# A change to a kernel

A Trainium2 kernel in raw Bass. Each change is traced through the code before it is run; then its result is given, and at the end why.

## The inputs

The reference program's inputs, by name, type and shape:

~~~text
x: float32 [16, 256, 128]
ctx_1024: float32 [16, 1601, 128]
g_xattn: float32 [2]
g_ffn: float32 [2]
L0_xattn_Wq: float32 [128, 128]
L0_xattn_bq: float32 [128]
L0_xattn_Wk: float32 [128, 128]
L0_xattn_bk: float32 [128]
L0_xattn_Wv: float32 [128, 128]
L0_xattn_bv: float32 [128]
L0_xattn_Wo: float32 [128, 128]
L0_xattn_bo: float32 [128]
L0_ffn_W1: float32 [8, 128, 512]
L0_ffn_b1: float32 [8, 512]
L0_ffn_W2: float32 [8, 512, 128]
L0_ffn_b2: float32 [8, 128]
L0_ffn_Wr: float32 [128, 8]
L0_ffn_br: float32 [8]
L1_xattn_Wq: float32 [128, 128]
L1_xattn_bq: float32 [128]
L1_xattn_Wk: float32 [128, 128]
L1_xattn_bk: float32 [128]
L1_xattn_Wv: float32 [128, 128]
L1_xattn_bv: float32 [128]
L1_xattn_Wo: float32 [128, 128]
L1_xattn_bo: float32 [128]
L1_ffn_W_qkv: float32 [128, 384]
L1_ffn_b_qkv: float32 [384]
L1_ffn_W_gate: float32 [128, 8]
L1_ffn_b_gate: float32 [8]
L1_ffn_W_experts: float32 [8, 128, 128]
L1_ffn_b_experts: float32 [8, 128]
~~~

## The kernel

This version passes the check below. Parts that the changes do not touch are left out, as marked.

~~~python
import numpy as np
import concourse.bass as bass
import concourse.mybir as mybir
from concourse.alu_op_type import AluOpType as ALU
from contextlib import ExitStack
F32 = mybir.dt.float32
BF16 = mybir.dt.bfloat16
U32 = mybir.dt.uint32
I32 = mybir.dt.int32
ACT = mybir.ActivationFunctionType
AX = mybir.AxisListType
B, S, D = 16, 256, 128
NK = 1601
H, HD = 16, 8
P = 128
QT = S // P
G, HG = 4, 4
E, FF = 8, 512
PT = FF // P
TOPK = 32
NC = -(-NK // P)
KC = 24
KCUT = [round(c * NK / KC) for c in range(KC + 1)]
BANK = 512
SCALE = float(1.0 / np.sqrt(HD))
EPS = 1e-5
NEG = -3.0e38
STEEP = 2.0 ** 66
GUARD = 60.0 / SCALE
ROUND = 2.0 ** -21
KPART = (0, 0, 0, 1, 1, 2)
QPART = (0, 1, 2, 0, 1, 0)
NT = len(KPART)
ROWS = NT * HD
ROWX = ROWS + 3
NG = B * G
KB = 4
QBUF = (2, 3)
SLOT = 32
BATCH = G * SLOT
# ... lines 41 to 43 left out
def chunk(n, c):
    return min(P, n - c * P)
def flat(x):
    return x[:, :, :].rearrange("p t d -> p (t d)")
SIGNAL = dict(
# ... lines 49 to 65 left out
ORDER = dict(
# ... lines 67 to 75 left out
RANK = {e: {name: n for n, name in enumerate(names)} for e, names in ORDER.items()}
class Timetable:
    def __init__(self):
        self.steps = {e: [] for e in ORDER}
        self.small = set()
        self.value, self.rings = {}, {}
    def put(self, engine, tick, name, *key):
        self.steps[engine].append((tick, RANK[engine][name], key, name))
        return tick
    def small_tick(self, tick):
        while tick in self.small:
            tick += 1
        self.small.add(tick)
        return tick
    def settle(self):
        for engine, steps in self.steps.items():
            steps.sort(key=lambda s: (s[0], s[1], s[2]))
            total = {}
            for tick, _, key, name in steps:
                if name in SIGNAL:
                    sem, n = SIGNAL[name]
                    total[sem] = total.get(sem, 0) + n
                    assert (name, key) not in self.value, (name, key)
                    self.value[name, key] = total[sem]
    def number(self, engine, ring, names):
        taken = [(name, key) for _, _, key, name in self.steps[engine] if name in names]
        self.rings[ring] = {x: n for n, x in enumerate(taken)}
        return taken
    def after(self, name, *key):
        return self.value[name, key]
    def before(self, name, *key):
        return self.value[name, key] - SIGNAL[name][1]
    def turn(self, ring, name, *key):
        return self.rings[ring][name, key]
def timetable():
    T = Timetable()
    put = T.put
    def norm(kind, b, at):
        put("dve", at, "ln_stats", kind, b)
        put("dve", at + 1, "ln_aggr", kind, b)
        put("pool", at + 1, "ln_pow", kind, b)
        put("dve", at + 3, "ln_scale", kind, b)
        s = T.small_tick(at + 4)
        put("pe", s, "ln_turn", kind, b)
        put("act", s + 1, "ln_copy", kind, b)
        return s + 2
    def split(at, name, *key):
        put("pool", at, "split", name, *key)
        put("sp", at + 2, "split_out", name, *key)
    def rows(l, g, at):
        s = T.small_tick(at)
        put("pe", s, "row_turn", l, g)
        put("act", s + 1, "row_minus", l, g)
        put("pool", s + 2, "shift", l, g)
        put("sp", s + 3, "rows_out", l, g)
        put("sp", s + 5, "rows_in", l, g)
    def weighed(l, g, at):
        put("act", at, "att_copy", l, g)
        s = T.small_tick(at + 1)
        put("pe", s, "u_turn", l, g)
        put("dve", s + 1, "o_norm", l, g)
        return s + 2
    def project(l, b, at):
        s = T.small_tick(at)
        put("pe", s, "o_turn", l, b)
        put("act", s + 1, "o_copy", l, b)
        s = T.small_tick(s + 2)
        put("pe", s, "o_proj", l, b)
        return put("dve", s + 1, "x_add", "01"[l], b) + 1
# ... lines 145 to 151 left out
        at = BATCH * b + PREP0
# ... lines 153 to 164 left out
        at = BATCH * b + PREP1
# ... lines 166 to 174 left out
        at = SLOT * g + SCAN0
        put("sp", at - 10, "q_in", 0, g)
        for hh in range(HG):
# ... lines 178 to 183 left out
        at = SLOT * g + ATT0
# ... lines 185 to 194 left out
        at = project(0, b, done)
# ... lines 196 to 201 left out
        at = s + 2
# ... lines 203 to 216 left out
    for g in range(NG):
        b, j = divmod(g, G)
        at = SLOT * g + SCAN1
        put("sp", at - 10, "q_in", 1, g)
        for hh in range(HG):
# ... lines 222 to 234 left out
        at = SLOT * g + ATT1
        for c in range(0, NC, 2):
            t = at + 3 * (c // 2)
            if c % KB == 0:
                put("sp", t - 5, "k_att", 1, g, c // KB)
            for cc in range(c, min(c + 2, NC)):
                put("pe", t, "s_1", g, cc)
# ... lines 242 to 248 left out
        at = project(1, b, done)
# ... lines 250 to 268 left out
        for jj, at in enumerate((edge, edge + 21, edge + 32, edge + 53)):
            zg = G * b + jj
            put("sp", at - 21, "kq_in", zg)
            for h in range(HG):
                put("pe", at - 18 + h, "z_score", zg, h)
                put("dve", at - 17 + h, "z_max", zg, h)
            rows(2, zg, at - 13)
            for c in range(QT):
                put("pe", at, "s_z", zg, c)
# ... lines 278 to 287 left out
    def __init__(self, engine):
        self.engine, self.known = engine, {}
    def wait_ge(self, sem, value):
        if self.known.get(sem.num, 0) < value:
            self.known[sem.num] = value
            self.engine.wait_ge(sem, value)
class Memory:
    pass
def build(nc, a, out):
    T = timetable()
    after, before, turn = T.after, T.before, T.turn
# ... lines 299 to 301 left out
    DRAIN = dict(w_k="w_k_out", w_v="w_v_out", w_q="w_q_out", u_q="u_q_out", z_qk="z_qk_out", v_w1="v_gelu",
                 z_moe="z_moe_out", c1="c1_out", s_z="exp_z", s_0="exp_0", s_1="exp_1")
    assert [(DRAIN[name], key) for name, key in T.rings["wide"]] == drains
    T.number("pe", "score", ("n0", "z_score"))
    T.number("dve", "score_out", ("n0_max", "z_max"))
    assert [(dict(n0="n0_max", z_score="z_max")[n], k) for n, k in T.rings["score"]] == list(T.rings["score_out"])
    weighings = T.number("pe", "pv", ("pv_z", "pv"))
    T.number("act", "prob", ("exp_z", "exp_0", "exp_1"))
    EXP = {"pv_z": lambda g, c: ("exp_z", (g, c)), "pv": lambda l, g, c: ("exp_%d" % l, (g, c))}
# ... lines 311 to 316 left out
    T.number("pool", "split", ("split",))
    k_atts, ctxs = (T.number("sp", n, (n,)) for n in ("k_att", "ctx_in"))
    smalls = T.number("pe", "small", ("b_o", "ln_turn", "row_turn", "u_turn", "o_turn", "o_proj", "route", "v_w2", "z_v",
                                      "flag"))
    ctx = ExitStack()
    with ctx, nc.allow_non_contiguous_dma(reason="small strided parts of weights and biases"):
        def sb(name, shape, dt=F32):
            return ctx.enter_context(nc.sbuf_tensor(name, shape, dt))
        def psum(name, n):
            return ctx.enter_context(nc.psum_tensor(name, [P, n], F32))
        def dram(name, shape, dt=F32):
            return nc.dram_tensor(name, shape, dt).ap()
# ... lines 329 to 336 left out
        m.b_rows = sb("b_rows", [65, E * D])
        one = [m.ones_rows[32 * n:32 * n + 1, :] for n in range(3)]
        b_2, b_e = m.b_rows[0:1, :], m.b_rows[32:33, :]
        b_o = [m.b_rows[64:65, l * D:(l + 1) * D] for l in range(2)]
        b_v2 = m.b_rows[64:65, 2 * D:3 * D]
        b_route = dict(v=m.b_rows[64:65, 3 * D:3 * D + E], z=m.b_rows[64:65, 3 * D + E:3 * D + 2 * E])
        w_route = dict(v=m.w_r, z=m.w_g)
        m.ctxT = sb("ctxT", [P, NK])
        m.v = [[sb(f"v{l}_{n}", [P, NC, H, HD + 1]) for n in range(2)] for l in range(2)]
        m.v2 = sb("v2", [P, QT, H, HD + 1])
        m.x = [sb(f"x{n}", [P, QT, D]) for n in range(5)]
        m.split = [(sb(f"split_f{n}", [P, BANK]), sb(f"split_b{n}", [P, 3, BANK], BF16)) for n in range(2)]
        m.q = [[sb(f"q{l}_{n}", [64, HG, S], BF16) for n in range(QBUF[l])] for l in range(2)]
        m.k_scan = [[sb(f"k_scan{l}_{n}", [ROWS, NK], BF16) for n in range(2)] for l in range(2)]
        m.k_att = [sb(f"k_att{n}", [64, HG, KB * P], BF16) for n in range(3)]
        m.kq_self = [(sb(f"k_self{n}", [64, HG, S], BF16), sb(f"q_self{n}", [64, HG, S], BF16)) for n in range(2)]
        m.s = [sb(f"s{n}", [P, NK]) for n in range(4)]
        m.cand = [sb(f"cand{n}", [P, KC, 8]) for n in range(2)]
        m.left = sb("left", [P, KC, 8])
        m.top, m.top_again = sb("top", [P, TOPK // 8 - 2, 8]), sb("top_again", [P, TOPK // 8 - 2, 8])
        m.ends = [sb(f"ends{n}", [P, HG * QT, 2, 8]) for n in range(2)]
        m.eighth, m.flag = sb("eighth", [P, 1]), [sb(f"flag{n}", [P, QT]) for n in range(2)]
        m.many, m.size, m.th = sb("many", [1, 1], I32), sb("size", [P, HG * QT]), sb("th", [P, HG * QT])
        m.part = sb("part", [P, HG * QT, 4])
        m.mx = [sb("mx0", [P, HG * QT]), m.th, sb("mx2", [P, HG * QT])]
        minus, res, shift = sb("minus", [72, P]), sb("res", [72, P]), sb("shift", [72, 3, P], BF16)
        m.minus, m.res = ([x[32 * l:32 * l + 8, :] for l in range(3)] for x in (minus, res))
        m.shift = [shift[32 * l:32 * l + 8, :, :] for l in range(3)]
# ... lines 365 to 379 left out
        wide = [psum(f"wide{n}", 2 * BANK) for n in range(2)]
        score = [psum(f"score{n}", BANK) for n in range(2)]
        att, small = psum("att", BANK), psum("small", BANK)
        d.k_stack = [dram(f"k_stack{l}", (B, NT, HD, H, NK), BF16) for l in range(2)]
        d.q_stack = [dram(f"q_stack{l}", (B, NT, HD, H, S), BF16) for l in range(2)]
        d.self_stack = [dram(f"self_stack{n}", (B, NT, HD, H, S), BF16) for n in range(2)]
        d.rows = [dram(f"rows{l}", (B, 3, G, HG * QT, P), BF16) for l in range(3)]
        def semaphore(name):
            return ctx.enter_context(nc.semaphore(name))
        m.sem = {name: semaphore(name) for name in sorted({s for s, _ in SIGNAL.values()})}
        sem = m.sem
        cand_done, ranked, redo = semaphore("cand_done"), semaphore("ranked"), semaphore("redo")
        consts, filled, m.set_up = semaphore("consts_done"), semaphore("ones_filled"), semaphore("zeros_set")
        sem["z_summed"] = semaphore("z_summed")
        prep_in, weights_in = semaphore("prep_weights_in"), semaphore("weights_in")
        x_in = [semaphore(f"x_in{n}") for n in range(5)]
        ctx_in, x_out = semaphore("ctx_in"), semaphore("x_out")
        split_out = [semaphore(f"split_out{n}") for n in range(2)]
        q_in = [[semaphore(f"q{l}_in{n}") for n in range(QBUF[l])] for l in range(2)]
        k_scan_in = [[semaphore(f"k_scan{l}_in{n}") for n in range(2)] for l in range(2)]
        rows_out = [semaphore(f"rows{l}_out") for l in range(3)]
        k_att_in = [semaphore(f"k_att_in{n}") for n in range(3)]
        kq_in = [semaphore(f"kq_self_in{n}") for n in range(2)]
# ... lines 403 to 425 left out
        ALL_PREP, ALL_LOADS = 16 * len(prep_loads), 16 * len(loads)
# ... lines 427 to 446 left out
        def stored(name, key):
            n = turn("split", "split", name, *key)
            return split_out[n % 2], 96 * (n // 2 + 1)
        def scan_tile(g, n):
            return HG * QT * g + n
        STAGES = dict(w=0, v=0, u=1, z=1)
        many_reg = nc.vector.alloc_register("many_reg")
        with nc.Block() as block:
            @block.tensor
            def _(tensor):
                q = Queue(tensor)
                def fill(name, *key):
                    n = turn("wide", name, *key)
                    if n >= 2:
                        q.wait_ge(sem["wide_done"], n - 1)
                    return wide[n % 2]
                def claim(name, *key):
                    n = turn("small", name, *key)
                    if n:
                        drain, of = small_drain(*smalls[n - 1])
                        if drain == "route_best":
                            q.wait_ge(sem["routed"], before(drain, *of) + 1)
                        elif drain == "check":
                            q.wait_ge(sem["checked"], before(drain, *of) + 1)
                        else:
                            q.wait_ge(sem[SIGNAL[drain][0]], after(drain, *of))
                    return small
                def turned(ps, src):
                    for t in range(QT):
                        r = tensor.transpose(ps[:, t * P:(t + 1) * P], src(t), m.ident[:, :])
                    r.then_inc(sem["small_full"], 1)
                q.wait_ge(consts, 1)
                q.wait_ge(sem["u_zero"], 1)
                tensor.matmul(att[:, 0:S], m.u[:, 0:P], m.u[:, :], start=True, stop=True)
                for tick, _, key, name in T.steps["pe"]:
                    if name == "b_o":
# ... lines 483 to 485 left out
                        q.wait_ge(prep_in, ALL_PREP)
                        tensor.matmul(ps[64:65, l * D:(l + 1) * D], m.b_v[:, l:l + 1], m.w_oT[:, l, :],
                                      start=True, stop=True, tile_position=(0, 64)).then_inc(sem["small_full"], 1)
                    elif name == "w_k":
                        l, b, k = key
                        ps, a0, n = fill(name, *key), k * BANK, min(BANK, NK - k * BANK)
                        q.wait_ge(prep_in, ALL_PREP)
                        q.wait_ge(ctx_in, 16 * (turn("ctx_in", "ctx_in", l, b) + 1))
                        tensor.matmul(ps[:, 0:n], m.w_kT[:, l, :], m.ctxT[:, a0:a0 + n],
                                      start=True, stop=True).then_inc(sem["wide_full"], 1)
                    elif name == "w_v":
                        l, b, k = key
                        ps = fill(name, *key)
                        for n, c in enumerate(range(4 * k, min(4 * k + 4, NC))):
                            kc = chunk(NK, c)
                            r = tensor.matmul(ps[0:kc, n * D:(n + 1) * D], m.ctxT[:, c * P:c * P + kc], m.w_vT[:, l, :],
                                              start=True, stop=True)
                        r.then_inc(sem["wide_full"], 1)
                    elif name == "ln_turn":
# ... lines 505 to 508 left out
                    elif name in ("w_q", "u_q", "z_qk"):
# ... lines 510 to 512 left out
                        w = m.w_qkv[:, key[1], :] if kind == "z" else m.w_qT[:, STAGES[kind], :]
                        tensor.matmul(ps[:, 0:S], w, m.xnT[kind][:, :], start=True,
                                      stop=True).then_inc(sem["wide_full"], 1)
                    elif name == "n0":
                        g, hh, n = key
                        i = turn("score", name, *key)
                        if n == 0:
                            kn = HG * g + hh
                            q.wait_ge(k_scan_in[0][kn % 2], 16 * (kn // 2 + 1))
                            q.wait_ge(q_in[0][g % QBUF[0]], 32 * (g // QBUF[0]) + 16)
                        if i >= 2:
                            q.wait_ge(sem["score_max"], i - 1)
                        qt, c = divmod(n, 4)
                        a0, wd = c * BANK, min(BANK, NK - c * BANK)
                        tensor.matmul(score[i % 2][:, 0:wd], m.q[0][g % QBUF[0]][0:ROWS, hh, qt * P:(qt + 1) * P],
                                      m.k_scan[0][(HG * g + hh) % 2][:, a0:a0 + wd],
                                      start=True, stop=True).then_inc(sem["score_full"], 1)
                    elif name == "c1":
                        g, n, c = key
                        hh, qt = divmod(n, QT)
                        ps = fill(name, *key)
                        if qt == 0 and c == 0:
                            kn = HG * g + hh
                            q.wait_ge(k_scan_in[1][kn % 2], 16 * (kn // 2 + 1))
                            q.wait_ge(q_in[1][g % QBUF[1]], 32 * (g // QBUF[1]) + 16)
                        a0, wd = c * 2 * BANK, min(2 * BANK, NK - c * 2 * BANK)
                        for x in range(0, wd, BANK):
                            n0, n1 = x, min(x + BANK, wd)
                            r = tensor.matmul(ps[:, n0:n1], m.q[1][g % QBUF[1]][0:ROWS, hh, qt * P:(qt + 1) * P],
                                              m.k_scan[1][(HG * g + hh) % 2][:, a0 + n0:a0 + n1], start=True, stop=True)
                        r.then_inc(sem["wide_full"], 1)
                    elif name == "row_turn":
                        l, g = key
                        ps = claim(name, *key)
                        if l == 0:
                            q.wait_ge(sem["n0_ready"], after("n0_all", g))
                        elif l == 1:
                            q.wait_ge(sem["least_done"], after("least", g))
                        else:
                            q.wait_ge(sem["score_max"], after("z_max", g, HG - 1))
                        tensor.transpose(ps[0:8, 0:P], m.mx[l][:, :], m.ident[:, :]).then_inc(sem["small_full"], 1)
                    elif name in ("s_0", "s_1"):
                        l, (g, c) = int(name[2]), key
                        kc, kn = chunk(NK, c), turn("k_att", "k_att", l, g, c // KB)
                        rows, landed = m.q[l][g % QBUF[l]], q_in[l][g % QBUF[l]]
                        ps = fill(name, *key)
                        if c % KB == 0:
                            q.wait_ge(k_att_in[kn % 3], 16 * (kn // 3 + 1))
                        if c == 0:
                            q.wait_ge(landed, 32 * (g // QBUF[l] + 1))
                        c0 = c % KB * P
                        for j in range(HG):
                            r = tensor.matmul(ps[0:kc, j * S:(j + 1) * S], m.k_att[kn % 3][0:ROWX, j, c0:c0 + kc],
                                              rows[0:ROWX, j, :], start=(j % 2 == 0), stop=(l == 0),
                                              skip_group_check=True)
                        r.then_inc(sem["wide_full"], 1)
                    elif name == "s_z":
                        g, c = key
                        k_self, q_self = m.kq_self[g % 2]
                        ps = fill(name, *key)
                        if c == 0:
                            q.wait_ge(kq_in[g % 2], 48 * (g // 2 + 1))
                        for j in range(HG):
                            r = tensor.matmul(ps[:, j * S:(j + 1) * S], k_self[0:ROWX, j, c * P:(c + 1) * P],
                                              q_self[0:ROWX, j, :], start=(j % 2 == 0), stop=True, skip_group_check=True)
                        r.then_inc(sem["wide_full"], 1)
                    elif name == "cut_add":
                        g, c = key
                        kc, n = chunk(NK, c), turn("below", "cut", *key)
                        ps = wide[turn("wide", "s_1", *key) % 2]
                        q.wait_ge(sem["cut_done"], n + 1)
                        for x in range(0, HG * S, BANK):
                            r = tensor.matmul(ps[0:kc, x:x + BANK], m.minus_ident[0:kc, 0:kc],
                                              m.below[n % 2][0:kc, x:x + BANK], start=False, stop=True,
                                              skip_group_check=True)
                        r.then_inc(sem["cut_added"], 1)
                    elif name in ("pv", "pv_z"):
                        n = turn("pv", name, *key)
                        if name == "pv":
                            l, g, c = key
                            b, j0 = divmod(g, G)
                            kc, end, v = chunk(NK, c), c == NC - 1, m.v[l][b % 2]
                            q.wait_ge(sem["wide_done"], after("w_v_out", l, b, c // 4))
                            q.wait_ge(sem["wide_done"], after("exp_%d" % l, g, c))
                        else:
                            l, (g, c) = 2, key
                            b, j0 = divmod(g, G)
                            kc, end, v = P, c == QT - 1, m.v2
                            q.wait_ge(sem["turned"], after("z_v_out", b))
                            q.wait_ge(sem["wide_done"], after("exp_z", g, c))
# ... lines 603 to 606 left out
                        for j in range(HG):
                            r = tensor.matmul(att[32 * j:32 * j + HD + 1, 0:S], v[0:kc, c, j0 * HG + j, :],
                                              m.prob[n % 3][0:kc, j * S:(j + 1) * S], start=(c == 0), stop=end,
                                              tile_position=(0, 32 * j), skip_group_check=True)
                        r.then_inc(sem["pv_done"], 1)
                    elif name == "u_turn":
# ... lines 613 to 621 left out
                    elif name == "o_proj":
# ... lines 623 to 626 left out
                        for t in range(QT):
                            tensor.matmul(ps[:, t * D:(t + 1) * D], m.oT[:, t * P:(t + 1) * P], m.w_oT[:, l, :],
                                          start=True, stop=False)
                            r = tensor.matmul(ps[:, t * D:(t + 1) * D], one[2], b_o[l], start=False, stop=True)
                        r.then_inc(sem["small_full"], 1)
                    elif name == "route":
# ... lines 633 to 635 left out
                        for t in range(QT):
                            tensor.matmul(ps[:, t * E:(t + 1) * E], m.xnT[kind][:, t * P:(t + 1) * P], w_route[kind][:, :],
                                          start=True, stop=False)
                            r = tensor.matmul(ps[:, t * E:(t + 1) * E], one[2], b_route[kind], start=False, stop=True)
                        r.then_inc(sem["small_full"], 1)
                    elif name == "v_w1":
                        b, e = key
                        ps = fill(name, *key)
                        for k in range(PT):
                            r = tensor.matmul(ps[:, k * S:(k + 1) * S], m.w_1[:, e, k * P:(k + 1) * P], m.xnT["v"][:, :],
                                              start=True, stop=True)
                        r.then_inc(sem["wide_full"], 1)
                    elif name == "v_w2":
# ... lines 649 to 652 left out
                        for t in range(QT):
                            tensor.matmul(ps[:, t * D:(t + 1) * D], one[0], b_2[:, e * D:(e + 1) * D],
                                          start=True, stop=False)
                            for k in range(PT):
                                r = tensor.matmul(ps[:, t * D:(t + 1) * D], hid[:, k, t * P:(t + 1) * P],
                                                  m.w_2[:, e, k, :], start=False, stop=(k == PT - 1))
                        r.then_inc(sem["small_full"], 1)
                    elif name == "z_v":
# ... lines 661 to 663 left out
                        for t in range(QT):
                            tensor.matmul(ps[:, t * D:(t + 1) * D], m.xnT["z"][:, t * P:(t + 1) * P], m.w_qkv[:, 2, :],
                                          start=True, stop=False)
                            r = tensor.matmul(ps[:, t * D:(t + 1) * D], one[2], b_v2, start=False, stop=True)
                        r.then_inc(sem["small_full"], 1)
                    elif name == "z_moe":
                        b, t = key
                        ps = fill(name, *key)
                        for x in range(0, E * D, BANK):
                            tensor.matmul(ps[:, x:x + BANK], m.xnT["z"][:, t * P:(t + 1) * P], m.w_e[:, x:x + BANK],
                                          start=True, stop=False)
                            r = tensor.matmul(ps[:, x:x + BANK], one[1], b_e[:, x:x + BANK], start=False, stop=True)
                        r.then_inc(sem["wide_full"], 1)
                    elif name == "z_score":
                        g, h = key
                        k_self, q_self = m.kq_self[g % 2]
                        i = turn("score", name, *key)
                        if h == 0:
                            q.wait_ge(kq_in[g % 2], 48 * (g // 2) + 32)
                        if i >= 2:
                            q.wait_ge(sem["score_max"], i - 1)
                        for t in range(QT):
                            r = tensor.matmul(score[i % 2][:, t * S:(t + 1) * S], q_self[0:ROWS, h, t * P:(t + 1) * P],
                                              k_self[0:ROWS, h, :], start=True, stop=True)
                        r.then_inc(sem["score_full"], 1)
                    elif name == "flag":
# ... lines 690 to 692 left out
                        tensor.matmul(ps[0:1, 0:QT], m.ones_col[:, :], m.flag[(HG * g + pair) % 2][:, :],
                                      start=True, stop=True).then_inc(sem["small_full"], 1)
            @block.scalar
            def _(scalar):
                q = Queue(scalar)
                def full(name, *key):
                    n = turn("wide", name, *key)
                    q.wait_ge(sem["wide_full"], n + 1)
                    return wide[n % 2]
                def prob(name, *key):
                    n = turn("prob", name, *key)
                    if n >= 3:
                        q.wait_ge(sem["pv_done"], n - 2)
                    return m.prob[n % 3]
                for tick, _, key, name in T.steps["act"]:
# ... lines 708 to 726 left out
                    elif name == "w_v_out":
                        l, b, k = key
                        cs = range(4 * k, min(4 * k + 4, NC))
                        ps, kc = full("w_v", *key), chunk(NK, cs[-1])
                        q.wait_ge(filled, 4)
                        if b >= 2:
                            q.wait_ge(sem["pv_done"], after("pv", l, G * (b - 2) + G - 1, NC - 1))
# ... lines 734 to 750 left out
                    elif name == "z_v_out":
                        b, = key
                        q.wait_ge(sem["small_full"], after("z_v", b))
                        q.wait_ge(filled, 5)
                        if b:
                            q.wait_ge(sem["pv_done"], after("pv_z", G * b - 1, QT - 1))
# ... lines 757 to 805 left out
                    elif name in ("exp_0", "exp_1", "exp_z"):
# ... lines 807 to 810 left out
                        if name == "exp_1":
                            q.wait_ge(sem["cut_added"], after("cut_add", *key))
                        scalar.activation(pr[0:kc, :], ps[0:kc, :], ACT.Exp, scale=SCALE).then_inc(sem["wide_done"], 1)
                    elif name == "att_copy":
                        l, g = key
# ... lines 816 to 824 left out
            def _(vector):
# ... lines 826 to 882 left out
                for tick, _, key, name in T.steps["dve"]:
# ... lines 884 to 952 left out
                    elif name == "check":
# ... lines 954 to 961 left out
                        with vector.If(vector.snap(many_reg, min_val=0, max_val=P) > 0):
                            vector.sem_clear(redo)
                            steps = 0
                            for n in range(QT):
# ... lines 966 to 968 left out
                                for i in range(TOPK // 8):
# ... lines 970 to 975 left out
                                    vector.wait_ge(redo, steps)
                        vector.nop(nofuse=True).then_inc(sem["checked"], 1)
                    elif name == "least":
                        g, = key
# ... lines 980 to 1103 left out
                    elif name == "z_add":
# ... lines 1105 to 1111 left out
                        for e in range(E):
                            w = r.one[:, t, e:e + 1]
                            if e == 0:
                                i = vector.tensor_scalar(r.acc[:, t, :], y[:, 0:D], w, None, ALU.mult)
                            else:
                                q.wait_ge(sem["z_added"], done + e)
                                i = vector.scalar_tensor_tensor(r.acc[:, t, :], y[:, e * D:(e + 1) * D], w, r.acc[:, t, :],
                                                                ALU.mult, ALU.add)
                            i.then_inc(sem["z_added"], 1)
            @block.gpsimd
            def _(gpsimd):
                q = Queue(gpsimd)
                gpsimd.memset(m.ident[:, :], 0.0).then_inc(m.set_up, 1)
                gpsimd.memset(m.minus_ident[:, :], 0.0).then_inc(m.set_up, 1)
                gpsimd.memset(m.ones_rows[:, :], 1.0)
                gpsimd.memset(m.ones_col[:, :], 1.0)
                gpsimd.memset(m.half[:, :], -0.5).then_inc(m.set_up, 1)
                q.wait_ge(m.set_up, 3)
                gpsimd.affine_select(out=m.minus_ident[:, :], in_=m.minus_ident[:, :], compare_op=ALU.not_equal, fill=-1.0,
                                     base=0, pattern=[[-1, P]], channel_multiplier=1)
                gpsimd.affine_select(out=m.ident[:, :], in_=m.ident[:, :], compare_op=ALU.not_equal, fill=1.0,
                                     base=0, pattern=[[-1, P]], channel_multiplier=1).then_inc(consts, 1)
                for n in range(2):
                    gpsimd.memset(m.v[0][n][:, :, :, :], 1.0).then_inc(filled, 1)
                for n in range(2):
                    gpsimd.memset(m.v[1][n][:, :, :, :], 1.0).then_inc(filled, 1)
                gpsimd.memset(m.v2[:, :, :, :], 1.0).then_inc(filled, 1)
                for k_att in m.k_att:
                    gpsimd.memset(k_att[:, :, :], 1.0).then_inc(filled, 1)
                for k_self, _ in m.kq_self:
                    gpsimd.memset(k_self[:, :, :], 1.0).then_inc(filled, 1)
                for j in range(E):
                    i = gpsimd.memset(m.iota8[:, j:j + 1], float(j))
                i.then_inc(filled, 1)
                done_before = filled, 11
                for tick, _, key, name in T.steps["pool"]:
                    q.wait_ge(*done_before)
                    done_before = sem[SIGNAL[name][0]], after(name, *key)
                    if name == "ln_pow":
                        q.wait_ge(sem["normed"], after("ln_aggr", *key))
                        gpsimd.tensor_tensor(m.rstd[:, :], m.rstd[:, :], m.half[:, :],
                                             ALU.pow).then_inc(sem["pow_done"], 1)
                    elif name == "split":
                        src, of = key[0], key[1:]
                        i, done = turn("split", name, *key), before(name, *key)
                        f, part = m.split[i % 2]
                        n = min(BANK, NK - of[2] * BANK) if src == "w_k" else S
                        q.wait_ge(sem["wide_done"], after(src + "_out", *of))
                        if i >= 2:
                            q.wait_ge(split_out[i % 2], 96 * (i // 2))
                        gpsimd.tensor_copy(part[:, 0, 0:n], f[:, 0:n]).then_inc(sem["split_done"], 1)
                        q.wait_ge(sem["split_done"], done + 1)
                        gpsimd.tensor_tensor(f[:, 0:n], f[:, 0:n], part[:, 0, 0:n],
                                             ALU.subtract).then_inc(sem["split_done"], 1)
                        q.wait_ge(sem["split_done"], done + 2)
                        gpsimd.tensor_copy(part[:, 1, 0:n], f[:, 0:n]).then_inc(sem["split_done"], 1)
                        q.wait_ge(sem["split_done"], done + 3)
                        gpsimd.tensor_tensor(part[:, 2, 0:n], f[:, 0:n], part[:, 1, 0:n],
                                             ALU.subtract).then_inc(sem["split_done"], 1)
                    elif name == "shift":
                        l, g = key
                        done, minus, res, rows = before(name, *key), m.minus[l], m.res[l], m.shift[l]
                        q.wait_ge(sem["turned"], after("row_minus", *key))
                        if g:
                            q.wait_ge(rows_out[l], 16 * g)
                        gpsimd.tensor_copy(rows[:, 0, :], minus[:, :]).then_inc(sem["shift_done"], 1)
                        q.wait_ge(sem["shift_done"], done + 1)
                        gpsimd.tensor_tensor(res[:, :], minus[:, :], rows[:, 0, :],
                                             ALU.subtract).then_inc(sem["shift_done"], 1)
                        q.wait_ge(sem["shift_done"], done + 2)
                        gpsimd.tensor_copy(rows[:, 1, :], res[:, :]).then_inc(sem["shift_done"], 1)
                        q.wait_ge(sem["shift_done"], done + 3)
                        gpsimd.tensor_tensor(rows[:, 2, :], res[:, :], rows[:, 1, :],
                                             ALU.subtract).then_inc(sem["shift_done"], 1)
            @block.sync
            def _(sync):
                q = Queue(sync)
                def load_prep():
                    for dst, src in prep_loads:
                        sync.dma_start(dst, src).then_inc(prep_in, 16)
                def load_weights():
                    for dst, src in loads:
                        sync.dma_start(dst, src).then_inc(weights_in, 16)
                load_prep()
                for tick, _, key, name in T.steps["sp"]:
                    if name == "x_in":
                        b, = key
                        if b >= 5:
                            q.wait_ge(x_out, 16 * (b - 4))
                        sync.dma_start(m.x[b % 5][:, :, :],
                                       a["x"][b, :, :].rearrange("(t p) d -> p t d", p=P)).then_inc(x_in[b % 5], 16)
                    elif name == "ctx_in":
                        l, b = key
                        n = turn("ctx_in", name, *key)
                        if n:
                            q.wait_ge(sem["wide_full"], after("w_v", *ctxs[n - 1][1], 3))
                            q.wait_ge(sem["wide_full"], after("w_k", *ctxs[n - 1][1], 3))
                        sync.dma_start(m.ctxT[:, :], a["ctx_1024"][b, :, :]).then_inc(ctx_in, 16)
                        if n == 0:
                            load_weights()
                    elif name == "split_out":
# ... lines 1213 to 1215 left out
                        a0 = of[2] * BANK if src == "w_k" else 0
                        n = min(BANK, NK - a0) if src == "w_k" else S
                        if src == "w_k":
                            stack, parts = d.k_stack[of[0]][of[1]], KPART
                        elif src == "z_qk":
                            stack, parts = d.self_stack[of[1]][of[0]], (QPART, KPART)[of[1]]
                        else:
                            stack, parts = d.q_stack[STAGES[src[0]]][of[0]], QPART
                        q.wait_ge(sem["split_done"], after("split", *key))
                        for k in range(NT):
                            sync.dma_start(stack[k, :, :, a0:a0 + n].rearrange("j h s -> h j s"),
                                           part[:, parts[k], 0:n]).then_inc(split_out[i % 2], 16)
                    elif name == "q_in":
                        l, g = key
                        b, j = divmod(g, G)
                        q.wait_ge(*stored(*(("w_q", (b,)), ("u_q", (b,)))[l]))
                        if g >= QBUF[l]:
                            q.wait_ge(sem["wide_full"], after("s_%d" % l, g - QBUF[l], NC - 1))
                        sync.dma_start(m.q[l][g % QBUF[l]][0:ROWS, :, :], d.q_stack[l][b, :, :, j * HG:(j + 1) * HG, :]
                                       .rearrange("n j h s -> (n j) h s")).then_inc(q_in[l][g % QBUF[l]], 16)
                    elif name == "k_scan":
                        l, g, hh = key
                        b, kn = g // G, HG * g + hh
                        if kn % H == 0:
                            for k in range(4):
                                q.wait_ge(*stored("w_k", (l, b, k)))
                        if kn >= 2 and l == 0:
                            q.wait_ge(sem["score_full"], after("n0", (kn - 2) // HG, (kn - 2) % HG, 7))
                        elif kn >= 2:
                            q.wait_ge(sem["wide_full"], after("c1", (kn - 2) // HG, (kn - 2) % HG * QT + 1, 1))
                        sync.dma_start(m.k_scan[l][kn % 2][:, :], d.k_stack[l][b, :, :, kn % H, :]
                                       .rearrange("n j s -> (n j) s")).then_inc(k_scan_in[l][kn % 2], 16)
                    elif name == "rows_out":
                        l, g = key
                        q.wait_ge(sem["shift_done"], after("shift", *key))
                        sync.dma_start(d.rows[l][g // G, :, g % G, :, :].rearrange("k a s -> a k s"),
                                       m.shift[l][:, :, :]).then_inc(rows_out[l], 16)
                    elif name == "rows_in":
                        l, g = key
                        if l < 2:
                            dst, landed = m.q[l][g % QBUF[l]], q_in[l][g % QBUF[l]]
                        else:
                            dst, landed = m.kq_self[g % 2][1], kq_in[g % 2]
                        q.wait_ge(rows_out[l], 16 * (g + 1))
                        sync.dma_start(dst[ROWS:ROWX, :, :].rearrange("k h s -> k (h s)"),
                                       d.rows[l][g // G, :, g % G, :, :].rearrange("k a s -> k (a s)")).then_inc(landed, 16)
                    elif name == "k_att":
                        l, g, kb = key
                        b, j = divmod(g, G)
                        n = turn("k_att", name, *key)
                        a0, wd = kb * KB * P, min(KB * P, NK - kb * KB * P)
                        q.wait_ge(filled, 8)
                        for k in range(4):
                            q.wait_ge(*stored("w_k", (l, b, k)))
                        if n >= 3:
                            pl, pg, pb = k_atts[n - 3][1]
                            q.wait_ge(sem["wide_full"], after("s_%d" % pl, pg, min(KB * pb + KB, NC) - 1))
                        sync.dma_start(m.k_att[n % 3][0:ROWS, :, 0:wd], d.k_stack[l][b, :, :, j * HG:(j + 1) * HG, a0:a0 + wd]
                                       .rearrange("n j h s -> (n j) h s")).then_inc(k_att_in[n % 3], 16)
                    elif name == "kq_in":
                        g, = key
                        b, j = divmod(g, G)
                        k_self, q_self = m.kq_self[g % 2]
                        q.wait_ge(filled, 10)
                        for n in range(2):
                            q.wait_ge(*stored("z_qk", (b, n)))
                        if g >= 2:
                            q.wait_ge(sem["wide_full"], after("s_z", g - 2, QT - 1))
                        for n, dst in ((1, k_self), (0, q_self)):
                            sync.dma_start(dst[0:ROWS, :, :], d.self_stack[n][b, :, :, j * HG:(j + 1) * HG, :]
                                           .rearrange("n j h s -> (n j) h s")).then_inc(kq_in[g % 2], 16)
                    elif name == "x_out":
                        b, = key
                        q.wait_ge(sem["x_done"], after("x_add", "z", b))
                        sync.dma_start(out[b, :, :].rearrange("(t p) d -> p t d", p=P), m.x[b % 5][:, :, :]).then_inc(x_out, 16)
                q.wait_ge(x_out, 16 * B)
_OUTS = [((B, S, D), "float32")]
def kernel(**inputs):
# ... lines 1294 to 1299 left out
    for name in inputs:
# ... lines 1301 to 1307 left out
        args[name] = nc.dram_tensor(f"in_{name}_dram", v.shape, _mybir.dt.from_np(v.dtype), kind="ExternalInput").ap()
    outs = [nc.dram_tensor(f"out_{i}_dram", shape, _mybir.dt.from_np(_np.dtype(dtype)), kind="ExternalOutput").ap()
# ... lines 1310 to 1314 left out
~~~

## The check

Each version is built for the chip and then run in the instruction-level simulator with its race detector on. The run must end, and the outputs must be finite and agree with the reference within bounds. A version can fail by a data race, a semaphore race, a deadlock, NaN or inf, wrong values, a read of memory that it has not written, or a refusal by the build. The simulator fills memory that was never written with NaN and refuses most reads of bytes that still belong to an earlier tile. The race detector takes semaphore waits and drains, with what follows from them, as order. Queue order serves between TensorE's matmuls and transposes, except in the row-tile case below; on another engine it does not order a compute instruction's write after an earlier compute instruction's read, whatever the distance. It also counts as data races, when nothing orders them, two engines on one PSUM bank and 32-partition quadrant, reads included; two matmuls from different row tiles of one tiling mode into one bank and quadrant; and two Pool instructions in which different Q7 cores both read or both write the same 16 partitions, the cores being counted from each operand's start partition. A wait on an engine's compute instruction covers its earlier compute instructions. Most reads of SBUF or PSUM bytes last written under another tensor's name are refused, padding included.

## Change 1, to the kernel above

~~~diff
--- before.py
+++ after.py
@@ -346,10 +346,10 @@
         m.v2 = sb("v2", [P, QT, H, HD + 1])
         m.x = [sb(f"x{n}", [P, QT, D]) for n in range(5)]
         m.split = [(sb(f"split_f{n}", [P, BANK]), sb(f"split_b{n}", [P, 3, BANK], BF16)) for n in range(2)]
-        m.q = [[sb(f"q{l}_{n}", [64, HG, S], BF16) for n in range(QBUF[l])] for l in range(2)]
-        m.k_scan = [[sb(f"k_scan{l}_{n}", [ROWS, NK], BF16) for n in range(2)] for l in range(2)]
-        m.k_att = [sb(f"k_att{n}", [64, HG, KB * P], BF16) for n in range(3)]
-        m.kq_self = [(sb(f"k_self{n}", [64, HG, S], BF16), sb(f"q_self{n}", [64, HG, S], BF16)) for n in range(2)]
+        m.q = [[sb(f"q{l}_{n}", [P, HG, S], BF16) for n in range(QBUF[l])] for l in range(2)]
+        m.k_scan = [[sb(f"k_scan{l}_{n}", [P, NK], BF16) for n in range(2)] for l in range(2)]
+        m.k_att = [sb(f"k_att{n}", [P, HG, KB * P], BF16) for n in range(3)]
+        m.kq_self = [(sb(f"k_self{n}", [P, HG, S], BF16), sb(f"q_self{n}", [P, HG, S], BF16)) for n in range(2)]
         m.s = [sb(f"s{n}", [P, NK]) for n in range(4)]
         m.cand = [sb(f"cand{n}", [P, KC, 8]) for n in range(2)]
         m.left = sb("left", [P, KC, 8])
@@ -524,7 +524,7 @@
                             q.wait_ge(sem["score_max"], i - 1)
                         qt, c = divmod(n, 4)
                         a0, wd = c * BANK, min(BANK, NK - c * BANK)
-                        tensor.matmul(score[i % 2][:, 0:wd], m.q[0][g % QBUF[0]][0:ROWS, hh, qt * P:(qt + 1) * P],
+                        tensor.matmul(score[i % 2][:, 0:wd], m.q[0][g % QBUF[0]][:, hh, qt * P:(qt + 1) * P],
                                       m.k_scan[0][(HG * g + hh) % 2][:, a0:a0 + wd],
                                       start=True, stop=True).then_inc(sem["score_full"], 1)
                     elif name == "c1":
@@ -538,7 +538,7 @@
                         a0, wd = c * 2 * BANK, min(2 * BANK, NK - c * 2 * BANK)
                         for x in range(0, wd, BANK):
                             n0, n1 = x, min(x + BANK, wd)
-                            r = tensor.matmul(ps[:, n0:n1], m.q[1][g % QBUF[1]][0:ROWS, hh, qt * P:(qt + 1) * P],
+                            r = tensor.matmul(ps[:, n0:n1], m.q[1][g % QBUF[1]][:, hh, qt * P:(qt + 1) * P],
                                               m.k_scan[1][(HG * g + hh) % 2][:, a0 + n0:a0 + n1], start=True, stop=True)
                         r.then_inc(sem["wide_full"], 1)
                     elif name == "row_turn":
@@ -562,8 +562,8 @@
                             q.wait_ge(landed, 32 * (g // QBUF[l] + 1))
                         c0 = c % KB * P
                         for j in range(HG):
-                            r = tensor.matmul(ps[0:kc, j * S:(j + 1) * S], m.k_att[kn % 3][0:ROWX, j, c0:c0 + kc],
-                                              rows[0:ROWX, j, :], start=(j % 2 == 0), stop=(l == 0),
+                            r = tensor.matmul(ps[0:kc, j * S:(j + 1) * S], m.k_att[kn % 3][:, j, c0:c0 + kc],
+                                              rows[:, j, :], start=(j % 2 == 0), stop=(l == 0),
                                               skip_group_check=True)
                         r.then_inc(sem["wide_full"], 1)
                     elif name == "s_z":
@@ -573,8 +573,8 @@
                         if c == 0:
                             q.wait_ge(kq_in[g % 2], 48 * (g // 2 + 1))
                         for j in range(HG):
-                            r = tensor.matmul(ps[:, j * S:(j + 1) * S], k_self[0:ROWX, j, c * P:(c + 1) * P],
-                                              q_self[0:ROWX, j, :], start=(j % 2 == 0), stop=True, skip_group_check=True)
+                            r = tensor.matmul(ps[:, j * S:(j + 1) * S], k_self[:, j, c * P:(c + 1) * P],
+                                              q_self[:, j, :], start=(j % 2 == 0), stop=True, skip_group_check=True)
                         r.then_inc(sem["wide_full"], 1)
                     elif name == "cut_add":
                         g, c = key
@@ -1121,6 +1121,7 @@
             @block.gpsimd
             def _(gpsimd):
                 q = Queue(gpsimd)
+                m.zeroed = 17
                 gpsimd.memset(m.ident[:, :], 0.0).then_inc(m.set_up, 1)
                 gpsimd.memset(m.minus_ident[:, :], 0.0).then_inc(m.set_up, 1)
                 gpsimd.memset(m.ones_rows[:, :], 1.0)
@@ -1136,14 +1137,22 @@
                 for n in range(2):
                     gpsimd.memset(m.v[1][n][:, :, :, :], 1.0).then_inc(filled, 1)
                 gpsimd.memset(m.v2[:, :, :, :], 1.0).then_inc(filled, 1)
-                for k_att in m.k_att:
-                    gpsimd.memset(k_att[:, :, :], 1.0).then_inc(filled, 1)
-                for k_self, _ in m.kq_self:
-                    gpsimd.memset(k_self[:, :, :], 1.0).then_inc(filled, 1)
+                for blank in (*m.q[0], *m.q[1], *(x for _, x in m.kq_self)):
+                    gpsimd.memset(blank[:, :, :], 0.0).then_inc(filled, 1)
+                for blank in (*m.k_scan[0], *m.k_scan[1]):
+                    gpsimd.memset(blank[:, :], 0.0).then_inc(filled, 1)
+                for blank in (*m.k_att, *(x for x, _ in m.kq_self)):
+                    q.wait_ge(filled, m.zeroed - 1)
+                    gpsimd.memset(blank[64:P, :, :], 0.0)
+                    gpsimd.memset(blank[32:64, :, :], 0.0).then_inc(filled, 1)
+                    q.wait_ge(filled, m.zeroed)
+                    gpsimd.memset(blank[32:ROWX, :, :], 1.0).then_inc(filled, 1)
+                    m.zeroed += 2
+                q.wait_ge(filled, 26)
                 for j in range(E):
                     i = gpsimd.memset(m.iota8[:, j:j + 1], float(j))
                 i.then_inc(filled, 1)
-                done_before = filled, 11
+                done_before = filled, 27
                 for tick, _, key, name in T.steps["pool"]:
                     q.wait_ge(*done_before)
                     done_before = sem[SIGNAL[name][0]], after(name, *key)
@@ -1228,6 +1237,7 @@
                     elif name == "q_in":
                         l, g = key
                         b, j = divmod(g, G)
+                        q.wait_ge(filled, 26)
                         q.wait_ge(*stored(*(("w_q", (b,)), ("u_q", (b,)))[l]))
                         if g >= QBUF[l]:
                             q.wait_ge(sem["wide_full"], after("s_%d" % l, g - QBUF[l], NC - 1))
@@ -1243,7 +1253,7 @@
                             q.wait_ge(sem["score_full"], after("n0", (kn - 2) // HG, (kn - 2) % HG, 7))
                         elif kn >= 2:
                             q.wait_ge(sem["wide_full"], after("c1", (kn - 2) // HG, (kn - 2) % HG * QT + 1, 1))
-                        sync.dma_start(m.k_scan[l][kn % 2][:, :], d.k_stack[l][b, :, :, kn % H, :]
+                        sync.dma_start(m.k_scan[l][kn % 2][0:ROWS, :], d.k_stack[l][b, :, :, kn % H, :]
                                        .rearrange("n j s -> (n j) s")).then_inc(k_scan_in[l][kn % 2], 16)
                     elif name == "rows_out":
                         l, g = key
@@ -1264,7 +1274,7 @@
                         b, j = divmod(g, G)
                         n = turn("k_att", name, *key)
                         a0, wd = kb * KB * P, min(KB * P, NK - kb * KB * P)
-                        q.wait_ge(filled, 8)
+                        q.wait_ge(filled, 26)
                         for k in range(4):
                             q.wait_ge(*stored("w_k", (l, b, k)))
                         if n >= 3:
@@ -1276,7 +1286,7 @@
                         g, = key
                         b, j = divmod(g, G)
                         k_self, q_self = m.kq_self[g % 2]
-                        q.wait_ge(filled, 10)
+                        q.wait_ge(filled, 26)
                         for n in range(2):
                             q.wait_ge(*stored("z_qk", (b, n)))
                         if g >= 2:
~~~

### Trace

1. Hunks in order.
   - Declarations: `m.q` (5 tiles), `m.k_att` (3) and `m.kq_self` (4) go from 64 to `P` partitions, `m.k_scan` (4) from `ROWS` = 48 to `P`. Bytes per partition are unchanged.
   - `n0`, `c1`: the stationary operand takes all 128 partitions of `m.q`, the moving operand all of `m.k_scan`.
   - `s_0`/`s_1`, `s_z`: both operands go from `ROWX` = 51 rows to 128.
   - Pool: the memsets are rewritten, `m.zeroed` counts, and the final `filled` value goes from 11 to 27.
   - Sync: `q_in` gains a wait, `k_scan` writes `[0:ROWS, :]`, and `k_att` and `kq_in` wait for 26 instead of 8 and 10.

2. Space. Does 48 or 64 to 128 partitions cost bytes? An SBUF allocation reserves its free-dimension bytes on all 128 partitions, so per-partition use stays the same. No sum is needed.

3. Operand shapes. `n0`: `m.q[0][..][:, hh, 128 columns]` is [128, 128], and `m.k_scan[0][..][:, a0:a0 + wd]` is [128, wd], with wd = 512, 512, 512, 65. Contraction sizes agree. `s_0`: `k_att[:, j, c0:c0+kc]` is [128, kc], `rows[:, j, :]` is [128, 256]; kc = 128, and 65 at c = 12. Output columns stay within one bank. Legal. `z_score` keeps `0:ROWS` on both sides.

4. Count of `filled` by hand. `m.v[0]`: 1, 2. `m.v[1]`: 3, 4. `m.v2`: 5. First blank loop: 2 + 3 + 2 = 7 tiles, reaching 12. `m.k_scan`: 4 tiles, reaching 16. `m.zeroed` starts at 17.
   - Trip 1 (k_att0): waits 16; `[64:P]` without increment; `[32:64]` gives 17; waits 17; `[32:ROWX]` of ones gives 18; zeroed = 19.
   - Trip 3: waits 20, reaches 21, waits 21, reaches 22.
   - Trip 5 (k_self1): waits 24, reaches 25, waits 25, reaches 26.
   Then `q.wait_ge(filled, 26)`, and iota8 makes 27, equal to `done_before = filled, 27`. Every waited value is produced by earlier instructions of the same queue, so none blocks.

5. Q7 cores. The whole-tile memsets start at partition 0, so core 4 writes 64–79. `blank[64:P]` starts at 64, so core 0 writes 64–79. Do those two meet unordered? Trip 1 waits for 16, the last increment before it, and a wait covers earlier instructions, including the ident and ones memsets. `[64:P]` (cores 0–3 on 64–127) and `[32:64]` (cores 0–1 on 32–63) touch disjoint 16-partition groups. `[32:ROWX]` puts core 0 on 32–47 and core 1 on 48–50, the same mapping as `[32:64]`, and is behind the wait for 17 anyway, which orders the overwrite of zeros by ones. Iota8, starting at partition 0, follows the wait for 26. The Trainium skill's GPSIMD page says consecutive Pool instructions are no barrier between the cores; here the waits supply the order.

6. Contents of `k_att` and `k_self`. Rows 64–127 and 51–63 are zero, 48–50 ones, and 32–47 ones until the DMA writes `[0:ROWS]`. Rows 0–31 are never memset; are they read unwritten? The `k_att` DMA writes rows 0–47 for columns `0:wd`; at kb = 3, wd = 1601 − 1536 = 65, and `s_0` at c = 12 reads exactly columns 0–64. `k_self` is written over all 256 columns. All 128 rows that are read have a writer.

7. Contents of `q`, `q_self` and `k_scan`. All are zeroed in full. `k_scan` rows 48–127 stay zero because its DMA now stops at `ROWS`. `q` rows 48–50 later hold shift rows. In `n0` and `c1` these meet zero rows of `k_scan`, adding exactly 0 if they are finite; the same rows are multiplied by 1 and exponentiated in `s_0`/`s_1` of the passing code, so a NaN or inf there would already show. In `s_0` rows 51–127 are zero times zero. The sums are unchanged.

8. New read of rows 48–50 by `n0`/`c1` against `rows_in`. This is the sharpest question: `n0(g)` now reads bytes that `rows_in(0, g)` and `rows_in(0, g-2)` write.
   - Older write: for g = 2, `n0` waits `32 * (2 // 2) + 16` = 48, which needs q_in(0), rows_in(0) and q_in(2). Could q_in(2) fill in for an unfinished rows_in(0)? q_in(2) is issued only after `after("s_0", 0, NC - 1)`, and `s_0(0, 0)` waited 32. So rows_in(0) has landed. For l = 1 with QBUF = 3, the same holds at g = 3.
   - Newer write: rows_in(0, g) waits `rows_out`, which waits `shift_done`, which waits `turned`, after `row_turn` on PE, which waits `n0_ready` after `n0_all(g)`. PE must have issued every `n0(g)` before `row_turn(g)` for those maxima to exist, and the completion of `row_turn` covers the earlier matmuls. For l = 1 the wait is `after("least", g)`, fed by the group's `c1` results. The printed waits close the PE side, since `c1(g)` reaches `least` through the drained scores; the candidate and merge lines between are left out.

9. The `k_scan` DMA has no `filled` wait. Does it race the zero memset? It follows `stored("w_k", ...)`, a wait on `split_out`; that DMA follows `split_done` of a Pool split, and Pool's first step waits `filled` 27. The memset is therefore ordered before the DMA, and through `k_scan_in` before PE's read of rows 48–127. The wait sits at `kn % H == 0`, starting with kn = 0, and SP issues in order.

10. Memsets against `q_in`, `k_att`, `kq_in`: each waits `filled` 26, covering all blanks. `rows_in` follows Pool's shift, which is later still. PE reads come through `q_in`, `k_att_in` and `kq_in`, so the zero rows are ordered transitively.

11. Unchanged `filled` waits: ScalarE waits 4 before writing `m.v` and 5 before `m.v2`; the first five increments are the same ones. Does a VectorE reader of iota8 rely on 11? Its routing lines are left out. Pool's first `ln_pow` follows `filled` 27, and the rstd it produces must reach `ln_scale` by `pow_done` before any routing on normalised rows, so order survives even an early count.

12. PE row tiles and PSUM. The contraction becomes full height, so `s_1` and `cut_add` share a full-height tile; the `start` flags, banks and drains are as before. `n0` at 128 rows and `z_score` at 48 share score banks, but `score_max` at `i - 1` separates the reuse.

13. Weighing. Nothing printed fails. The riskiest new access is the read of `q` rows 48–50 by `n0` and `c1`, closed by `q.wait_ge(q_in[0][g % QBUF[0]], 32 * (g // QBUF[0]) + 16)` for `n0` and its counterpart on `q_in[1]` for `c1` on one side and `row_turn`'s wait on the other; the Pool start-partition changes are closed by the waits on `m.zeroed`. Residual doubt rests on omitted lines. The forecast is a pass.

Verdict before the run: it passes the check (chance of passing: 90 in 100).

### Result

The version passed the check. It also gave the right result on a Trainium2 chip.

## Why change 1 passed

A near version failed with a data race:

~~~text
RaceCondition: Serialization hazard (Pool instruction with Q7 core 0 writing SBUF partitions 32-47 then Pool instruction with Q7 core 2 writing SBUF partitions 32-47): the earlier instruction is Pool instruction #43 and engine Pool is only synchronized with Pool instructions through #42 when the current instruction issues; two Q7 cores both reading, or both writing, the same 16 SBUF partitions at the same time can corrupt data and hang the Pool engine (seen on trn2 hardware). Make the Pool engine wait for the earlier instruction's completion before it issues the current one.
Earlier instruction:
[cut]
~~~

From that version to this one:

~~~diff
--- before.py
+++ after.py
@@ -1149,4 +1149,5 @@
                     gpsimd.memset(blank[32:ROWX, :, :], 1.0).then_inc(filled, 1)
                     m.zeroed += 2
+                q.wait_ge(filled, 26)
                 for j in range(E):
                     i = gpsimd.memset(m.iota8[:, j:j + 1], float(j))
~~~

The decisive place is where the Pool engine goes from memsets that start at partition 32 to ones that start at partition 0. Its cores are counted from the operand's start partition (settled here). In `gpsimd.memset(blank[32:ROWX, :, :], 1.0)` core 0 writes 32–47, while in `gpsimd.memset(m.iota8[:, j:j + 1], float(j))` core 2 writes 32–47. The check's rule, repeated by the message, is that two Q7 cores writing the same 16 partitions must be ordered. The GPSIMD page agrees that consecutive Pool instructions are no barrier.

Inside the loop `q.wait_ge(filled, m.zeroed - 1)` and `q.wait_ge(filled, m.zeroed)` order the neighbours. After the last trip `filled` is due to reach 26, but the last value waited for is 25. Only the added `q.wait_ge(filled, 26)` covers the final memset of ones.

The near version lacks that line. Its message shows Pool synchronized through #42, with #43 as core 0 on 32–47 followed by core 2 on 32–47. That is likely the last memset of ones and the first `iota8` memset; the message's operands are cut.

The widened operands hold as well. Extra `m.k_scan` rows are zero, and its DMA now stops at `0:ROWS`.

The trace in hindsight. The forecast was right. Step 5 decided it: it named the core shift and closed it with "Iota8, starting at partition 0, follows the wait for 26". The count in step 4 holds: 5 + 7 + 4 = 16, then two increments for each of five tiles gives 26, and `iota8` makes 27. Step 13 is inexact where it says the Pool start-partition changes are closed by the waits on `m.zeroed`: the near version has those waits too, and the last change, from 32 back to 0 at `iota8`, is closed only by `q.wait_ge(filled, 26)`. Step 8 partly rested on left-out lines between `c1` or `n0_max` and `least` or `n0_all`, and step 11 on the unseen routing and `ln_scale` lines. The pass settles both doubts for the checker; the right result on the chip shows no harm there in that run.

To carry over. When Pool memsets are split by partition range, map each operand's cores from its own start partition and check that a wait or an explicit drain covers the last shifted memset before the next Pool instruction that starts elsewhere and has another core write the same 16 partitions.
